# A change to a kernel

A Trainium2 kernel in raw Bass. Each change is traced through the code before it is run; then its result is given, and at the end why.

## The inputs

The reference program's inputs, by name, type and shape:

~~~text
L0_attn_x: float32 [4, 512, 128]
L0_attn_W_dq: float32 [64, 128]
L0_attn_W_uq: float32 [128, 64]
L0_attn_W_dkv: float32 [64, 128]
L0_attn_W_uk: float32 [128, 64]
L0_attn_W_uv: float32 [128, 64]
L0_attn_W_o: float32 [128, 128]
L0_ffn_router_w: float32 [128, 8]
L0_ffn_w0_kernel: float32 [8, 128, 688]
L0_ffn_w1_kernel: float32 [8, 128, 688]
L0_ffn_wo_kernel: float32 [8, 688, 128]
L1_attn_Wq: float32 [128, 128]
L1_attn_Wk: float32 [128, 128]
L1_attn_Wv: float32 [128, 128]
L1_attn_Wo: float32 [128, 128]
L1_attn_bo: float32 [128]
L1_ffn_Wr1: float32 [128, 32]
L1_ffn_br1: float32 [32]
L1_ffn_Wr2: float32 [32, 8]
L1_ffn_br2: float32 [8]
L1_ffn_Ws1: float32 [128, 512]
L1_ffn_bs1: float32 [512]
L1_ffn_Ws2: float32 [512, 128]
L1_ffn_bs2: float32 [128]
L1_ffn_We1: float32 [8, 128, 512]
L1_ffn_be1: float32 [8, 512]
L1_ffn_We2: float32 [8, 512, 128]
L1_ffn_be2: float32 [8, 128]
~~~

## The kernel

This version passes the check below. Parts that the changes do not touch are left out, as marked.

~~~python
from contextlib import ExitStack
import concourse.bass as bass
from concourse import mybir
F32 = mybir.dt.float32
F32R = mybir.dt.float32r
BF16 = mybir.dt.bfloat16
ALU = mybir.AluOpType
ACT = mybir.ActivationFunctionType
AX = mybir.AxisListType.X
P = 128
BATCH, SEQ, C = 4, 512, 128
TOK = BATCH * SEQ
TILES = TOK // P
QT = SEQ // P
BLOCKS = TOK // 512
EPS = 1e-5
G, E = 8, 8
GTOK = TOK // G
CAP = (int(2.0 * GTOK / E) + 3) // 4 * 4
HID0 = 688
HCH = -(-HID0 // P)
# ... lines 22 to 27 stand in the diff
E1 = E + 1
RH = C // 4
# ... lines 30 to 33 left out
NH = 16
HD = C // NH
KVL = 64
# ... lines 37 to 44 left out
MAX_SECOND = {0: 1, 2: 4, 4: 7, 7: 11}
WEIGH = [(kt, q, q + (SEQ - P * kt) // 2) for kt in range(QT) for q in (P * kt, P * kt + (SEQ - P * kt) // 2)][:5]
# ... lines 47 to 52 stand in the diff
CONST_N = 0
for _name, _n in CONST_PARTS:
    CONST_AT[_name] = (CONST_N, CONST_N + _n)
    CONST_N += _n
def constants():
    import numpy as np
    t = np.zeros((P, CONST_N), np.float32)
    def part(name):
        a, b = CONST_AT[name]
        return t[:, a:b]
# ... lines 63 to 76 stand in the diff
    part("k_one")[:, 0] = np.where((lane == MROW) | (lane == MROW + 1), 1.0, 0.0)
    return t
class Chain:
    def __init__(self, eng, sem):
        self.eng, self.sem, self.n, self.i, self.per = eng, sem, 0, None, 0
    def step(self, ins):
        self.need(self.mark(ins))
# ... lines 84 to 87 left out
    def need(self, n):
# ... lines 89 to 95 left out
def program(nc, a, const, out):
    ctx = ExitStack()
    with ctx:
        where = {}
        def sb(name, shape, dt=F32):
            where[name] = -(-nc.sbuf_base // 32) * 32
            return ctx.enter_context(nc.sbuf_tensor(name, shape, dt))
        def over(name, under, skip, shape, dt):
            return nc.alloc_sbuf_tensor_at(name, shape, dt, offset=where[under] + skip)
# ... lines 105 to 108 left out
        K = sb("consts", [P, CONST_N])
        def const_part(name):
            lo, hi = CONST_AT[name]
            return K[:, lo:hi]
        IDENT, IOTA = const_part("ident"), const_part("iota")
        REV, SLOT0 = const_part("rev"), const_part("slot0")
        Q_LO, K_LO, K_ONE = const_part("q_lo"), const_part("k_lo"), const_part("k_one")
        ident_b = sb("ident_b", [P, P], BF16)
        upper_b = sb("upper_b", [P, P], BF16)
        ones_b = sb("ones_b", [P, P], BF16)
        sel_b = sb("sel_b", [P, E * P], BF16)
        mask_qk_b = sb("mask_qk_b", [P, P], BF16)
        mask_kq_b = sb("mask_kq_b", [P, P], BF16)
        ones = sb("ones", [1, P])
        X = sb("X", [P, TILES, C])
        normed = sb("normed", [P, 2 * TOK])
        XN = normed[:, 0:TOK].rearrange("p (t c) -> p t c", t=TILES)
# ... lines 126 to 134 left out
        def tt(name):
            return sb(name, [P, TILES])
# ... lines 137 to 144 stand in the diff
        aarena = sb("aarena", [P, max(10 * SEQ, E1 * HID1)], F32R)
        at = [(2 * HID0 + HCH * C) * n for n in range(2)]
        w0_s = [warena[:, o:o + HID0] for o in at]
# ... lines 148 to 159 stand in the diff
        br1c = sb("br1c", [RH, 1])
        wr2 = sb("wr2", [RH + 1, E])
        be1c = sb("be1c", [P, E1, ICH])
        be2c = sb("be2c", [P, E1])
        u1 = sb("u1", [P, E1, HID1])
        d1 = sb("d1", [P, E1, ICH, C])
        u1l = over("u1_low", "u1", 0, [P, E1, HID1], F32R)
        d1l = over("d1_low", "d1", 0, [P, E1, ICH, C], F32R)
        u1h = over("u1_high", "aarena", 0, [P, E1, HID1], F32R)
        d1h = over("d1_high", "warena", 0, [P, E1, ICH, C], F32R)
        eo_f = eo[:, :, :, :].rearrange("p g e c -> p (g e c)")
        h1 = eo_f[0:RH + 1, 0:TOK]
        wpad = sb("wpad", [P, TILES, VW])
        wide_f = wide[:, :, :].rearrange("p t s -> p (t s)")
# ... lines 174 to 182 left out
        part, total = eo_f[:, TOK:TOK + 512], eo_f[:, TOK + 512:TOK + 1024]
        wT = eo_f[0:VW, TOK + 1024:TOK + 1024 + TOK // 2].bitcast(BF16)
        awk, at = {}, 0
# ... lines 186 to 192 stand in the diff
        wq_rep = sb("wq_rep", [P, NH, 4, HD])
        wk_rep = sb("wk_rep", [P, NH, 4, HD])
        wv = sb("wv", [C, C])
        wqkv = sb("wqkv", [P, 3 * C])
        woT1 = sb("woT1", [C, C])
# ... lines 198 to 216 left out
        hmax, hsum, hrec = [sb(n, [P, 4, NH]) for n in ("hmax", "hsum", "hrec")]
        pvs = sb("pvs", [P, 2, NH, HD])
# ... lines 219 to 224 stand in the diff
            sem(n) for n in "x_in const_in aw_in f0_in f1_in consts_up zeros_up x_out".split()]
        vec_self, act_self, pool_self = sem("vec_self"), sem("act_self"), sem("pool_self")
        prep_ps, prep_sb = sem("prep_ps"), sem("prep_sb")
# ... lines 228 to 234 stand in the diff
        MX = "qkv_ps qkv prod max sub ex pv_free pv o o_out rows ot_ps ot out_ps x"
        PH = [sems("f0a", F0), sems("at0", AT), sems("f0b", F0),
# ... lines 237 to 243 left out
        def head_products(u, slot, q0, q1):
            n = q1 - q0
            q4 = qk_t[:, slot, 0:C].rearrange("p (q d) -> p q d", q=NH)[:, q0:q1, :].unsqueeze(2).to_broadcast([P, n, NH, HD])
# ... lines 247 to 255 stand in the diff
                for part in range(2):
                    eng.dma_start(qs[j][MROW + part:MROW + part + 97:32, :].bitcast(F32), nm[:, part, :].bitcast(F32))\
# ... lines 258 to 267 stand in the diff
                sp.dma_start(w0_s[n], a["L0_ffn_w0_kernel"][e, :, :].rearrange("e m h -> m (e h)"))\
# ... lines 269 to 274 left out
                sp.dma_start(wo_s[n][0:HSZ[-1], HCH - 1, :], wo[HP * (HCH - 1):HID0, :]).then_inc(s[f"w_up{n}"], 16)
# ... lines 276 to 287 left out
            def mixing(s):
                with sp.Fori(0, BATCH) as i:
# ... lines 290 to 295 left out
                    rows = heads_d[bass.ds(i, 1), :, :, :].rearrange("b h s d -> (b h s d)")
# ... lines 297 to 307 left out
            sp.wait_ge(x_out, 64)
        @block.gpsimd
        def _(pool):
# ... lines 311 to 314 left out
            pool.memset(wk_rep[:, :, :, :], 0.0)
            pool.memset(wpad[:, :, :], 0.0).then_inc(zeros_up, 1)
# ... lines 317 to 328 stand in the diff
                    pool.tensor_copy(va[j][:, :, :, 0:HD],
                                     vtok[:, bass.ds(4 * b, 4), 4 * HD * j:4 * HD * (j + 1)]
# ... lines 331 to 361 left out
                def step(u, j, first=False, last=False):
                    if not last:
                        products(u + 1, (j + 1) % 4)
                    if not first:
                        weigh(u - 1, (j + 3) % 4)
                    less_max(u, j)
# ... lines 368 to 377 left out
            def bias_row(s):
# ... lines 379 to 389 stand in the diff
                    pool.wait_ge(s["silu"], k + 1)
                    pool.tensor_tensor(hid_l[:, k % RING, :], hid_f[:, k % RING, :],
                                       hid_h[:, k % RING, :].bitcast(F32), ALU.subtract).then_inc(s["rest_s"], 1)
                def add(i, e):
# ... lines 394 to 398 left out
                    pool.tensor_tensor(total if e == E - 1 else part, part, wout[:, e % 2, :], ALU.add).then_inc(s["sum"], 1)
# ... lines 400 to 412 left out
        def _(act):
# ... lines 414 to 425 left out
            act.dma_start(wr2[0:RH, :], a[f1 + "Wr2"]).then_inc(f1_in, 16)
            act.dma_start(wr2[RH:RH + 1, :], a[f1 + "br2"].rearrange("(o e) -> o e", o=1)).then_inc(f1_in, 16)
            act.dma_start(u1[:, 0:E, :], a[f1 + "We1"].rearrange("e c i -> c e i")).then_inc(f1_in, 16)
            act.dma_start(u1[:, E, :], a[f1 + "Ws1"]).then_inc(f1_in, 16)
            for e in range(E):
                act.dma_start(d1[:, e, :, :], a[f1 + "We2"][e].rearrange("(c p) o -> p c o", p=P)).then_inc(f1_in, 16)
            act.dma_start(d1[:, E, :, :], a[f1 + "Ws2"].rearrange("(c p) o -> p c o", p=P)).then_inc(f1_in, 16)
            def norm(s):
                act.wait_ge(ln["var"], s["half"] + 1)
                act.activation(std[:, :], std[:, :], ACT.Sqrt).then_inc(ln["std"], 1)
                for q in range(4):
# ... lines 437 to 457 stand in the diff
                        for c in range(HCH):
                            m = HSZ[c]
                            k = 2 * HCH * i + HCH * n + c
                            act.wait_ge(s["up"], k + 1)
                            act.wait_ge(s["hid"], k + 1)
                            act.activation(gel[0:m, c % 2, :], B[c % 2][0:m, :], ACT.Gelu_apprx_tanh)\
                               .then_inc(s["gelu"], 1)
# ... lines 465 to 476 stand in the diff
                    act.wait_ge(s["h1_ps"], q + 1)
# ... lines 478 to 519 left out
                def step(u, j, base, do):
                    n = base
                    for x in range(8):
                        kt, rp = x // 2, x % 2
                        q0 = P * kt
                        act.wait_ge(s["st"], 8 * u + x + 1)
                        act.activation(pt[:, kt, 2 * rp:2 * rp + 2, q0:SEQ], pairs[1 + rp][:, :, q0:SEQ],
                                       ACT.Exp, scale=SCALE).then_inc(s["exp"], 1)
                        if x in (0, 4) and "a" in do:
                            hi(n, x // 4)
                            n += 1
                        if x == 1 and "o" in do:
                            act.wait_ge(s["pv"], u)
                            act.activation(osb, B[7], ACT.Copy).then_inc(s["os"], 1)
                        if x == 2 and "m" in do:
                            max_hi(n, u + 1, (j + 1) % 4)
                            n += 1
# ... lines 537 to 552 left out
            def mixing(s):
# ... lines 554 to 579 left out
                for u in range(12, TILES):
                    if u + 2 < TILES:
                        evacuate(u + 2, (u + 2) % 4)
# ... lines 583 to 591 stand in the diff
        @block.vector
        def _(dve):
            ch = Chain(dve, vec_self)
            def bc(col, n=E):
# ... lines 596 to 638 stand in the diff
                ch.step(ins)
                for t in range(TILES):
                    ins = dve.bn_aggr(mv[:, t, :], stats[:, t, :])
                ch.step(ins)
                dve.tensor_scalar(std[:, :], mv[:, :, 1], EPS, None, ALU.add).then_inc(ln["var"], 1)
# ... lines 644 to 648 left out
                if s["split"] is not None:
                    for q in range(BLOCKS):
                        dve.wait_ge(ln["xt"], BLOCKS * s["half"] + q + 1)
                        cols = slice(512 * q, 512 * q + 512)
                        dve.tensor_tensor(XTL[:, cols], B[q % 2], XTH[:, cols].bitcast(F32), ALU.subtract)\
                           .then_inc(ln["xl"], 1)
            def softmax(s, bank):
# ... lines 656 to 658 left out
                dve.tensor_tensor(lg[:, :, :], lps, bc(top[:, :]), ALU.subtract).then_inc(s["shifted"], 1)
# ... lines 660 to 663 left out
            def first_max(src, gate, one_hot):
                ch.step(dve.tensor_reduce(gate[:, :], src[:, :, :], AX, ALU.max))
                ch.step(dve.tensor_tensor(eq[:, :, :], src[:, :, :], bc(gate[:, :]), ALU.is_equal))
# ... lines 667 to 701 stand in the diff
                       .then_inc(s["disp"], 1)
                with dve.Fori(0, E // 2) as i:
                    for n in range(2):
                        for c in range(HCH):
                            m = HSZ[c]
# ... lines 707 to 724 stand in the diff
                first_max(raw, gate1, m1)
                ch.step(dve.scalar_tensor_tensor(rest[:, :, :], m1[:, :, :], -2.0, raw[:, :, :], ALU.mult, ALU.add))
                first_max(rest, gate2, m2)
                dve.tensor_tensor(e2t[:, :], gate2[:, :], gate1[:, :], ALU.subtract).then_inc(s["dlt"], 1)
# ... lines 729 to 796 left out
                def split(n, u, j, k):
                    dve.wait_ge(s["a_full"], n + 1)
                    dve.wait_ge(s["a_hi"], 2 * u + k + 1)
                    dst, lo = ((qs, Q_LO), (ks, K_LO))[k]
                    dve.scalar_tensor_tensor(dst[j], qk_hi[:, k, :].bitcast(F32), lo, B[projected(n)], ALU.mult, ALU.add)\
                       .then_inc(s["a_free"], 1)
# ... lines 803 to 830 left out
                def step(u, b, j, base, do):
                    n = base
                    for x in range(8):
                        if "b" in do:
                            maxima(u + 2, (j + 2) % 4, MAX_FIRST[x])
                        if x == 7 and "o" in do:
                            heads_add(n - 1, u - 1, b if j else b - 1, (j + 3) % 4)
                        if x in (1, 5) and "a" in do:
                            split(n, u + 3, (j + 3) % 4, x // 4)
                            n += 1
                        if x == 3 and "m" in do:
                            max_lo(n, u + 1, (j + 1) % 4)
                            n += 1
                        if x == 6 and "o" in do:
                            heads_out(n, u - 1)
                            n += 1
                        if "b" in do and x in MAX_SECOND:
                            maxima(u + 2, (j + 2) % 4, MAX_SECOND[x])
# ... lines 849 to 870 left out
            def mixing(s):
# ... lines 872 to 881 left out
                def step(u, j, score=True, total=True, out=True):
                    summed = ch.n
                    if score:
                        dve.wait_ge(s["qkv"], u + 1)
                        made = ch.mark(dve.tensor_tensor(*head_products(u, j, 0, NH - POOL_HEADS), ALU.mult))
                    if out:
                        ch.need(summed)
                        inverse = ch.mark(dve.reciprocal(hrec[:, (j + 2) % 4, :], hsum[:, (j + 2) % 4, :]))
                        outputs(u - 2, (j + 2) % 4)
                    if score:
                        ch.need(made)
                        dve.wait_ge(s["prod"], u + 1)
                        p4 = prod[:, j % 2, :].rearrange("p (q k d) -> p q k d", q=NH, k=NH)
                        reduced = ch.mark(dve.tensor_reduce(sc_t[:, j, :, :], p4, AX, ALU.add))
                    if out:
                        ch.need(inverse)
                        divide(u - 2, (j + 2) % 4)
                    if score:
                        ch.need(reduced)
                        dve.tensor_reduce(hmax[:, j, :], sc_t[:, j, :, :], AX, ALU.max).then_inc(s["max"], 1)
                    if total:
                        dve.wait_ge(s["ex"], u)
                        ch.mark(dve.tensor_reduce(hsum[:, (j + 3) % 4, :], pr_t[:, (j + 3) % 4, :, :], AX, ALU.add))
# ... lines 905 to 921 left out
                step(16, 0, score=False)
# ... lines 923 to 970 stand in the diff
                    if t % 4 == 0 and t >= 8:
                        pe.wait_ge(ln["xt"], BLOCKS * s["half"] + t // 4 - 1)
                        if s["split"] is not None:
                            pe.wait_ge(ln["xl"], BLOCKS * s["split"] + t // 4 - 1)
                    ins = pe.transpose(B[(t // 4) % 2][:, P * (t % 4):P * (t % 4) + P], XN[:, t, :], IDENT)
                    if t % 4 == 3:
# ... lines 977 to 985 stand in the diff
                ins.then_inc(s["logits"], 1)
                def par(m, k):
                    return m.rearrange("p (g k) e -> p g k e", k=2)[:, :, k, :]
                pe.wait_ge(s["m1"], 1)
                ps = B[3][:, 0:TILES * E].rearrange("p (t e) -> p t e", e=E)
# ... lines 991 to 994 left out
                ps = B[4][:, 0:TILES * E].rearrange("p (t e) -> p t e", e=E)
# ... lines 996 to 1002 left out
                for g in range(G):
                    if g >= 2:
                        pe.wait_ge(s["ei"], g - 1)
# ... lines 1006 to 1013 stand in the diff
                        pe.wait_ge(s[f"w_up{n}"], 64 * i + 64)
                        xin = ei[:, bass.ds(2 * i + n, 1), :, :].rearrange("p e g c -> p (e g c)")
                        def down(c):
                            if c == 0:
                                pe.wait_ge(s["eo"], 2 * i + n + 1)
                            pe.wait_ge(s["hid"], 2 * HCH * i + HCH * n + c + 3)
# ... lines 1020 to 1023 left out
                        for c in range(HCH):
                            m = HSZ[c]
                            hc = slice(HP * c, HP * c + m)
                            pe.wait_ge(s["hid"], 2 * HCH * i + HCH * n + c + 1)
                            pe.matmul(B[c % 2][0:m, :], w0_s[n][:, hc], xin, start=True, stop=True)
                            pe.matmul(B[2 + c % 2][0:m, :], w1_s[n][:, hc], xin, start=True, stop=True)\
# ... lines 1030 to 1066 stand in the diff
                    pe.matmul(out, wh, xh, start=start, stop=False)
                    pe.matmul(out, wh, xl, start=False, stop=False)
                    return pe.matmul(out, wl, xh, start=False, stop=stop)
                for q in range(BLOCKS):
                    pe.wait_ge(ln["xt"], BLOCKS * s["half"] + q + 1)
                    pe.wait_ge(ln["xl"], BLOCKS * s["split"] + q + 1)
                    if q >= 2:
                        pe.wait_ge(s["h1"], q - 1)
                    cols = slice(512 * q, 512 * q + 512)
                    parts(B[4 + q % 2][0:RH, :], wr1_h[:, :], wr1_l[:, :], XTH[:, cols], XTL[:, cols]).then_inc(s["h1_ps"], 1)
                pe.wait_ge(s["ones_row"], 1)
                pe.wait_ge(s["h1"], BLOCKS)
# ... lines 1079 to 1081 left out
                def up(k, block, e, c):
                    if not (isinstance(k, int) and k < ICH):
                        pe.wait_ge(s["silu"], k - ICH + 1)
                    cols = bass.ds(512 * block, 512)
                    h = slice(P * c, P * c + P)
                    parts(B[c], u1h[:, e, h], u1l[:, e, h], XTH[:, cols], XTL[:, cols]).then_inc(s["up"], 1)
# ... lines 1088 to 1094 stand in the diff
                    if i == 2:
# ... lines 1096 to 1104 left out
                pe.wait_ge(s["silu"], BLOCKS * ICH)
# ... lines 1106 to 1120 left out
                def turn(i):
                    pe.wait_ge(s["sum"], (E - 1) * (i + 1))
                    if not (isinstance(i, int) and i == 0):
                        pe.wait_ge(s["x"], i)
                    for k in range(4):
                        ins = pe.transpose(B[5][:, P * k:P * k + P], total[:, P * k:P * k + P], IDENT)
                    ins.then_inc(s["out"], 1)
                def block(i, first=False, last=False):
                    for e in range(E):
                        for c in range(ICH):
# ... lines 1131 to 1136 left out
                            pe.wait_ge(s["rest"], E * ICH * i + ICH * e + c + 1)
# ... lines 1138 to 1146 left out
                block(BLOCKS - 1, last=True)
# ... lines 1148 to 1153 stand in the diff
                        pe.wait_ge(s["a_free"], n)
                    w = (wq_rep, wk_rep)[k][:, 4 * j:4 * j + 4, :, :].rearrange("p r s d -> p (r s d)")
                    pe.matmul(B[projected(n)], w, XT[:, bass.ds(SEQ * b, SEQ)], start=True, stop=True).then_inc(s["a_full"], 1)
# ... lines 1157 to 1168 left out
                def rows(u, j, g):
# ... lines 1170 to 1208 left out
                def step(u, b, j, base, do):
                    n = base
                    pe.wait_ge(s["a_free"], base)
                    pe.wait_ge(s["nm_dma"], 32 * (u + 1))
                    for x in range(8):
                        if "b" in do:
                            rows(u + 2, (j + 2) % 4, MAX_FIRST[x])
                        scores(u, j, x)
                        if x == 0 and "a" in do:
                            project(n, b + 1 if j else b, (j + 3) % 4, 0)
                            n += 1
                        if x == 2 and "m" in do:
                            max_rows(n, u + 1, (j + 1) % 4)
                            n += 1
                        if x == 4 and "a" in do:
                            project(n, b + 1 if j else b, (j + 3) % 4, 1)
                            n += 1
                        if x == 6 and "o" in do:
                            heads_turn(n, u - 1)
                            n += 1
                        if "b" in do and x in MAX_SECOND:
                            rows(u + 2, (j + 2) % 4, MAX_SECOND[x])
                        if x < 2 and "o" in do:
                            weigh(u - 1, (j + 3) % 4, *WEIGH_LAST[x])
                        if x > 2:
                            weigh(u, j, *WEIGH[x - 3])
# ... lines 1235 to 1258 left out
            def mixing(s):
# ... lines 1260 to 1273 left out
                for t in range(TILES):
                    pe.wait_ge(ln["xt"], BLOCKS * s["half"] + t // 4 + 1)
# ... lines 1276 to 1279 left out
                    if t in (9, 13):
# ... lines 1281 to 1290 stand in the diff
INPUTS = ["L0_attn_x", "L0_attn_W_dq", "L0_attn_W_uq", "L0_attn_W_dkv", "L0_attn_W_uk", "L0_attn_W_uv", "L0_attn_W_o",
# ... lines 1292 to 1295 left out
def kernel(**inputs):
# ... lines 1297 to 1306 left out
    const = nc.dram_tensor("in_const", (P, CONST_N), F32, kind="ExternalInput").ap()
# ... lines 1308 to 1311 left out
~~~

## The check

Each version is built for the chip and then run in the instruction-level simulator with its race detector on. The run must end, and the outputs must be finite and agree with the reference within bounds. A version can fail by a data race, a semaphore race, a deadlock, NaN or inf, wrong values, a read of memory that it has not written, or a refusal by the build. The simulator fills memory that was never written with NaN and refuses most reads of bytes that still belong to an earlier tile. The race detector takes semaphore waits and drains, with what follows from them, as order. Queue order serves between TensorE's matmuls and transposes, except in the row-tile case below; on another engine it does not order a compute instruction's write after an earlier compute instruction's read, whatever the distance. It also counts as data races, when nothing orders them, two engines on one PSUM bank and 32-partition quadrant, reads included; two matmuls from different row tiles of one tiling mode into one bank and quadrant; and two Pool instructions in which different Q7 cores both read or both write the same 16 partitions, the cores being counted from each operand's start partition. A wait on an engine's compute instruction covers its earlier compute instructions. Most reads of SBUF or PSUM bytes last written under another tensor's name are refused, padding included.

## Change 1, to the kernel above

~~~diff
--- before.py
+++ after.py
@@ -22,6 +22,8 @@
 HP = 8 * -(-HID0 // (8 * HCH))
 HSZ = [min(HP, HID0 - HP * c) for c in range(HCH)]
 SLOTS = E * CAP
+TURN = [2, 4]
+OUT0 = [2, 3, 4, 7]
 EP = SLOTS // P
 HID1 = 512
 ICH = HID1 // P
@@ -47,6 +49,7 @@
 WEIGH_LAST = [(QT - 2, SEQ - P, SEQ), (QT - 1, SEQ - P, SEQ)]
 VW = 32
 F1_LOADS = E + 7
+SPLITS = 2 * E1 + 1
 CONST_PARTS = [("ident", P), ("iota", SLOTS), ("upper", P), ("mask_qk", P), ("mask_kq", P),
                ("sel", E * P), ("rev", E), ("slot0", E), ("q_lo", 1), ("k_lo", 1), ("k_one", 1)]
 CONST_AT = {}
@@ -63,14 +66,14 @@
     row = np.arange(P)[:, None]
     col = np.arange(P)[None, :]
     part("ident")[:] = row == col
-    part("iota")[:] = np.arange(SLOTS)
+    part("iota")[:] = 1 + np.arange(SLOTS)
     part("upper")[:] = row < col
     part("mask_qk")[:] = np.where(col > row, NEG, 0.0)
     part("mask_kq")[:] = np.where(row > col, NEG, 0.0)
     for e in range(E):
         part("sel")[e:WPARTS * E:E, e * P:(e + 1) * P] = 1.0
     part("rev")[:] = E - np.arange(E)
-    part("slot0")[:] = CAP * np.arange(E)
+    part("slot0")[:] = 1 + CAP * np.arange(E)
     lane = np.arange(P) % 32
     part("q_lo")[:, 0] = np.where(lane // HD == 1, -1.0, 0.0)
     part("k_lo")[:, 0] = np.where(lane // HD == 2, -1.0, np.where((lane == MROW) | (lane == MROW + 1), 1.0, 0.0))
@@ -137,8 +140,8 @@
         lg, ex, raw, eq, key, m1, rest, m2, tmp8 = [te("r_" + n) for n in
                                                    "lg ex raw eq key m1 rest m2 tmp8".split()]
         m1_b, m1c_b, m2_b = te("r_m1b", BF16), te("r_m1cb", BF16), te("r_m2b", BF16)
-        top, sm, rs, km, gate1, gate2, val1, val2, slot1, slot2 = [tt("t_" + n) for n in
-                                                                   "top sm rs km gate1 gate2 val1 val2 slot1 slot2".split()]
+        top, sm, rs, km, gate1, gate2, slot1, slot2 = [tt("t_" + n) for n in
+                                                                   "top sm rs km gate1 gate2 slot1 slot2".split()]
         w1t, w2t, e2t, dent = [tt("t_" + n) for n in "w1 w2 e2 den".split()]
         rw = sb("rw", [P, E])
         warena = sb("warena", [P, max(2 * (2 * HID0 + HCH * C), E1 * HID1)])
@@ -148,12 +151,13 @@
         w1_s = [warena[:, o + HID0:o + 2 * HID0] for o in at]
         wo_s = [warena[:, o + 2 * HID0:o + 2 * HID0 + HCH * C].rearrange("p (c m) -> p c m", c=HCH) for o in at]
         wide = sb("wide", [P, TILES, SLOTS])
-        dsp = sb("dsp", [P, 2, SLOTS])
+        dsp = over("dsp", "aarena", 0, [P, 4, SLOTS], F32)
+        cmb = over("cmb", "aarena", 4 * 4 * SLOTS, [P, 4, SLOTS], F32)
+        cmb_tmp = over("cmb_tmp", "aarena", 4 * 8 * SLOTS, [P, 2, SLOTS], F32)
         ei = sb("ei", [P, E, G, CAP])
         eo = sb("eo", [P, G, E, CAP])
         gel = normed[:, 0:2 * 512].rearrange("p (k s) -> p k s", k=2)
         hid = normed[:, 2 * 512:(2 + HCH) * 512].rearrange("p (c s) -> p c s", c=HCH)
-        cmb_tmp = sb("cmb_tmp", [P, 2, SLOTS])
         wr1 = sb("wr1", [P, RH])
         wr1_h = sb("wr1_h", [P, RH], F32R)
         wr1_l = sb("wr1_l", [P, RH], F32R)
@@ -186,7 +190,7 @@
         for n, rows, cols in (("dq", KVL, C), ("uq", C, KVL), ("dkv", KVL, C), ("uk", C, KVL), ("uv", C, KVL),
                               ("o", C, C), ("q1", C, C), ("k1", C, C), ("v1", C, C), ("o1", C, C),
                               ("uqT", KVL, C), ("woT0", C, C), ("mqT", C, C), ("keffT", KVL, C), ("veff", KVL, C), ("be1_rows", E1 * ICH, P), ("be2_rows", E1, C)):
-            awk[n] = wide_f[0:rows, at:at + cols]
+            awk[n] = eo_f[0:rows, at:at + cols]
             at += cols
         uqT, woT0, mqT, keffT, veff, be1_rows, be2_rows = [awk[n] for n in
                                                           "uqT woT0 mqT keffT veff be1_rows be2_rows".split()]
@@ -219,6 +223,11 @@
         heads_d = nc.dram_tensor("heads_d", (BATCH, NH, SEQ, HD), F32).ap()
         orec = sb("orec", [P, 16])
         otmp = sb("otmp", [P, 16, HD])
+        prepared = [(uqT, KVL, C), (woT0, C, C), (wq_rep[:, :, 0:3, :], C, C), (mqT, C, C), (keffT, KVL, C), (veff, KVL, C),
+                    (wk_rep[:, :, 0:3, :], C, C), (wv[:, :], C, C)] + \
+                   [(wqkv[:, C * n:C * n + C], C, C) for n in range(3)] + \
+                   [(woT1[:, :], C, C), (be1c[:, :, :].rearrange("p e c -> p (e c)"), P, E1 * ICH), (be2c[:, :], P, E1)]
+        repeated = (2, 6)
         pairs = [ctx.enter_context(nc.psum_tensor(f"banks{n}", [P, 2, 512], F32)) for n in range(4)]
         B = [pairs[n // 2][:, n % 2, :] for n in range(8)]
         x_in, const_in, aw_in, f0_in, f1_in, consts_up, zeros_up, x_out = [
@@ -228,7 +237,7 @@
         ln = sems("ln", "var std xn xt_ps xt xl")
         split_h, split_l = sem("split_h"), sem("split_l")
         F0 = ("logits shifted ex m1 p1 m1c p2 gates disp disp_ps ei w_up0 w_up1 up gelu hid down eo cmb "
-              "eot_ps eot ct_ps ct out out_free")
+              "eot_ps eot ct_ps ct out x")
         F1 = ("ones_row h1_ps h1 logits shifted ex dlt e2 wpad wt_ps wt wb_ps wb up silu hi rest_s rest down shared "
               "wout sum out x")
         AT = ("v_ps v va a_full a_hi a_free qk mx_ps mx nm_hi nm nm_dma st exp pv os heads")
@@ -247,9 +256,11 @@
             k4 = qk_t[:, slot, C:2 * C].rearrange("p (k d) -> p k d", k=NH).unsqueeze(1).to_broadcast([P, n, NH, HD])
             return prod[:, slot % 2, :].rearrange("p (q k d) -> p q k d", q=NH, k=NH)[:, q0:q1, :, :], q4, k4
         def expert_weights(n):
-            if n < E1:
-                return u1[:, n, :], u1h[:, n, :], u1l[:, n, :]
-            return [w[:, n - E1, :, :].rearrange("p c o -> p (c o)") for w in (d1, d1h, d1l)]
+            if n == 0:
+                return wr1[:, :], wr1_h[:, :], wr1_l[:, :]
+            if n <= E1:
+                return u1[:, n - 1, :], u1h[:, n - 1, :], u1l[:, n - 1, :]
+            return [w[:, n - 1 - E1, :, :].rearrange("p c o -> p (c o)") for w in (d1, d1h, d1l)]
         def nm_dmas(eng, s, units):
             for u, j in units:
                 eng.wait_ge(s["nm"], u + 1)
@@ -258,10 +269,10 @@
                        .then_inc(s["nm_dma"], 16)
         @block.sync
         def _(sp):
-            sp.dma_start(K[:, :], const).then_inc(const_in, 16)
             xv = a["L0_attn_x"].rearrange("b (t p) c -> p (b t) c", p=P)
             for q in range(4):
                 sp.dma_start(X[:, 4 * q:4 * q + 4, :], xv[:, 4 * q:4 * q + 4, :]).then_inc(x_in, 16)
+            sp.dma_start(K[:, :], const).then_inc(const_in, 16)
             sp.dma_start(rw[:, :], a["L0_ffn_router_w"]).then_inc(f0_in, 16)
             def load_expert(s, n, e):
                 e = bass.ds(e, 1)
@@ -317,12 +328,13 @@
             def combine_rows(s):
                 pool.wait_ge(s["gates"], 1)
                 for t in range(TILES):
+                    if t >= 4:
+                        pool.wait_ge(s["ct_ps"], t - 3)
                     for n, (sl, gate) in enumerate(((slot1, gate1), (slot2, gate2))):
                         ins = pool.tensor_scalar(cmb_tmp[:, n, :], IOTA, sl[:, t:t + 1], gate[:, t:t + 1],
                                                  ALU.is_equal, ALU.mult)
                     ch.step(ins)
-                    ins = pool.tensor_tensor(wide[:, t, :], cmb_tmp[:, 0, :], cmb_tmp[:, 1, :], ALU.add)
-                    ins.then_inc(s["cmb"], 1)
+                    pool.tensor_tensor(cmb[:, t % 4, :], cmb_tmp[:, 0, :], cmb_tmp[:, 1, :], ALU.add).then_inc(s["cmb"], 1)
                     pool.wait_ge(s["cmb"], t + 1)
             def values(s):
                 def fill(b, j):
@@ -379,11 +391,11 @@
                 pool.wait_ge(ln["xt"], BLOCKS * s["half"] + 1)
                 pool.memset(h1[RH:RH + 1, :], 1.0).then_inc(s["ones_row"], 1)
             def split_weights():
-                for n in range(2 * E1):
+                for n in range(SPLITS):
                     full, hi, lo = expert_weights(n)
                     pool.wait_ge(split_h, n + 1)
                     pool.tensor_tensor(lo, full, hi.bitcast(F32), ALU.subtract).then_inc(split_l, 1)
-                pool.wait_ge(split_l, 2 * E1)
+                pool.wait_ge(split_l, SPLITS)
             def mixture1(s):
                 bias_row(s)
                 for k in range(BLOCKS * ICH):
@@ -437,21 +449,31 @@
                     act.wait_ge(ln["xt_ps"], BLOCKS * s["half"] + q + 1)
                     dst = XT if s["split"] is None else XTH
                     act.activation(dst[:, 512 * q:512 * q + 512], B[q % 2], ACT.Copy).then_inc(ln["xt"], 1)
-            def high_weights(first):
+            def high_weights():
                 act.wait_ge(f1_in, 16 * F1_LOADS)
-                for n in range(first, first + E1):
+                for n in range(SPLITS):
                     full, hi, _ = expert_weights(n)
                     act.activation(hi, full, ACT.Copy).then_inc(split_h, 1)
-            def mixture0(s, split):
+            def take(k):
+                dst, rows, cols = prepared[k]
+                act.wait_ge(prep_ps, k + 1)
+                src = B[k % 2][0:rows, 0:cols]
+                if k in repeated:
+                    src = src.rearrange("p (h d) -> p h d", h=NH).unsqueeze(2).to_broadcast([P, NH, 3, HD])
+                act.activation(dst, src, ACT.Copy).then_inc(prep_sb, 1)
+            def mixture0(s, first):
                 norm(s)
-                if split:
-                    high_weights(0)
                 act.wait_ge(s["shifted"], 1)
                 act.activation(ex[:, :, :], lg[:, :, :], ACT.Exp).then_inc(s["ex"], 1)
+                if first:
+                    act.wait_ge(zeros_up, 1)
                 for g in range(G):
                     act.wait_ge(s["disp_ps"], g + 1)
                     act.activation(ei[:, :, g, :], B[5 + g % 2].rearrange("p (e c) -> p e c", e=E), ACT.Copy)\
                        .then_inc(s["ei"], 1)
+                    if first:
+                        for k in range(2 * g, min(2 * g + 2, len(prepared))):
+                            take(k)
                 act.sem_inc(s["eo"], 1)
                 with act.Fori(0, E // 2) as i:
                     for n in range(2):
@@ -465,12 +487,12 @@
                         act.wait_ge(s["down"], 2 * i + n + 1)
                         act.activation(eo[:, :, bass.ds(2 * i + n, 1), :].rearrange("p g e c -> p g (e c)"),
                                        B[4].rearrange("p (g c) -> p g c", g=G), ACT.Copy).then_inc(s["eo"], 1)
-                if split:
-                    high_weights(E1)
                 for g in range(G):
                     act.wait_ge(s["eot_ps"], g + 1)
                     act.activation(ei[:, g, :, :].rearrange("p a b -> p (a b)"), B[g % 2], ACT.Copy)\
                        .then_inc(s["eot"], 1)
+                if not first:
+                    high_weights()
             def mixture1(s):
                 norm(s)
                 for q in range(BLOCKS):
@@ -583,9 +605,9 @@
                     exponentials(u, u % 4)
                 turned(BATCH - 2)
                 turned(BATCH - 1)
-            mixture0(PH[0], False)
+            mixture0(PH[0], True)
             attention(PH[1])
-            mixture0(PH[2], True)
+            mixture0(PH[2], False)
             mixture1(PH[3])
             mixing(PH[4])
             mixture1(PH[5])
@@ -596,43 +618,13 @@
                 return col.unsqueeze(2).to_broadcast([P, TILES, n])
             def bce(row):
                 return row.unsqueeze(1).to_broadcast([P, TILES, E])
-            dve.wait_ge(const_in, 16)
-            dve.tensor_copy(ident_b[:, :], IDENT)
-            dve.tensor_copy(upper_b[:, :], const_part("upper"))
-            dve.tensor_copy(sel_b[:, :], const_part("sel"))
-            dve.tensor_copy(mask_qk_b[:, :], const_part("mask_qk"))
-            dve.tensor_copy(mask_kq_b[:, :], const_part("mask_kq")).then_inc(consts_up, 1)
-            def prep():
-                dve.wait_ge(zeros_up, 1)
-                k = 0
-                def take(dst, rows, cols):
-                    nonlocal k
-                    dve.wait_ge(prep_ps, k + 1)
-                    dve.tensor_copy(dst, B[k % 2][0:rows, 0:cols]).then_inc(prep_sb, 1)
-                    k += 1
-                def rep(dst):
-                    nonlocal k
-                    dve.wait_ge(prep_ps, k + 1)
-                    for cp in range(3):
-                        ins = dve.tensor_copy(dst[:, :, cp, :], B[k % 2][:, 0:C].rearrange("p (h d) -> p h d", h=NH))
-                    ins.then_inc(prep_sb, 1)
-                    k += 1
-                take(uqT, KVL, C)
-                take(woT0, C, C)
-                rep(wq_rep)
-                take(mqT, C, C)
-                take(keffT, KVL, C)
-                take(veff, KVL, C)
-                rep(wk_rep)
-                take(wv[:, :], C, C)
-                for n in range(3):
-                    take(wqkv[:, C * n:C * n + C], C, C)
-                take(woT1[:, :], C, C)
-                take(be1c[:, :, :].rearrange("p e c -> p (e c)"), P, E1 * ICH)
-                take(be2c[:, :], P, E1)
-                dve.wait_ge(f1_in, 16 * F1_LOADS)
-                ch.step(dve.tensor_copy(wr1_h[:, :], wr1[:, :]))
-                dve.tensor_tensor(wr1_l[:, :], wr1[:, :], wr1_h[:, :].bitcast(F32), ALU.subtract).then_inc(prep_sb, 1)
+            def tables():
+                dve.wait_ge(const_in, 16)
+                dve.tensor_copy(ident_b[:, :], IDENT)
+                dve.tensor_copy(upper_b[:, :], const_part("upper"))
+                dve.tensor_copy(sel_b[:, :], const_part("sel"))
+                dve.tensor_copy(mask_qk_b[:, :], const_part("mask_qk"))
+                dve.tensor_copy(mask_kq_b[:, :], const_part("mask_kq")).then_inc(consts_up, 1)
             def norm(s):
                 for t in range(TILES):
                     ins = dve.bn_stats(stats[:, t, :], X[:, t, :])
@@ -667,35 +659,37 @@
                 ch.step(dve.tensor_tensor(key[:, :, :], eq[:, :, :], bce(REV), ALU.mult))
                 ch.step(dve.tensor_reduce(km[:, :], key[:, :, :], AX, ALU.max))
                 ch.step(dve.tensor_tensor(one_hot[:, :, :], key[:, :, :], bc(km[:, :]), ALU.is_equal))
-            def slots(ps, one_hot, val, slot):
-                ch.step(dve.tensor_scalar(eq[:, :, :], ps, float(CAP), None, ALU.is_lt))
-                ch.step(dve.tensor_tensor(one_hot[:, :, :], one_hot[:, :, :], eq[:, :, :], ALU.mult))
+            def kept(ps, one_hot):
+                ch.step(dve.scalar_tensor_tensor(one_hot[:, :, :], ps, float(CAP), one_hot[:, :, :], ALU.is_lt, ALU.mult))
+            def slots(ps, one_hot, slot):
                 ch.step(dve.tensor_tensor(tmp8[:, :, :], ps, bce(SLOT0), ALU.add))
                 ch.step(dve.tensor_tensor(tmp8[:, :, :], tmp8[:, :, :], one_hot[:, :, :], ALU.mult))
-                ch.step(dve.tensor_reduce(slot[:, :], tmp8[:, :, :], AX, ALU.add))
-                ch.step(dve.tensor_reduce(val[:, :], one_hot[:, :, :], AX, ALU.add))
-                ch.step(dve.scalar_tensor_tensor(slot[:, :], slot[:, :], -1.0, val[:, :], ALU.add, ALU.add))
-            def mixture0(s):
+                return dve.tensor_reduce(slot[:, :], tmp8[:, :, :], AX, ALU.add)
+            def mixture0(s, first):
                 norm(s)
+                if first:
+                    tables()
+                dve.sem_inc(s["hid"], 2)
                 softmax(s, B[2])
                 first_max(raw, gate1, m1)
-                ch.step(dve.tensor_tensor(tmp8[:, :, :], raw[:, :, :], m1[:, :, :], ALU.mult))
-                ch.step(dve.tensor_tensor(rest[:, :, :], raw[:, :, :], tmp8[:, :, :], ALU.subtract))
+                ch.step(dve.scalar_tensor_tensor(rest[:, :, :], m1[:, :, :], 0.5, raw[:, :, :], ALU.is_lt, ALU.mult))
                 first_max(rest, gate2, m2)
                 dve.tensor_copy(m1_b[:, :, :], m1[:, :, :])
                 dve.tensor_copy(m2_b[:, :, :], m2[:, :, :]).then_inc(s["m1"], 1)
                 dve.wait_ge(s["p1"], 1)
-                slots(B[3][:, 0:TILES * E].rearrange("p (t e) -> p t e", e=E), m1, val1, slot1)
+                places = B[3][:, 0:TILES * E].rearrange("p (t e) -> p t e", e=E)
+                kept(places, m1)
                 dve.tensor_copy(m1c_b[:, :, :], m1[:, :, :]).then_inc(s["m1c"], 1)
-                dve.tensor_tensor(gate1[:, :], gate1[:, :], val1[:, :], ALU.mult).then_inc(s["hid"], 2)
-                dve.wait_ge(s["hid"], 2)
+                ch.step(slots(places, m1, slot1))
                 dve.wait_ge(s["p2"], 1)
-                slots(B[4][:, 0:TILES * E].rearrange("p (t e) -> p t e", e=E), m2, val2, slot2)
-                dve.tensor_tensor(gate2[:, :], gate2[:, :], val2[:, :], ALU.mult).then_inc(s["gates"], 1)
+                places = B[4][:, 0:TILES * E].rearrange("p (t e) -> p t e", e=E)
+                kept(places, m2)
+                slots(places, m2, slot2).then_inc(s["gates"], 1)
+                dve.wait_ge(s["gates"], 1)
                 for t in range(TILES):
-                    d = t % 2
-                    if t >= 2:
-                        dve.wait_ge(s["disp_ps"], t // 2)
+                    d = t % 4
+                    if t >= 4:
+                        dve.wait_ge(s["disp_ps"], t // 2 - 1)
                     dve.tensor_scalar(dsp[:, d, :], IOTA, slot1[:, t:t + 1], None, ALU.is_equal).then_inc(s["disp"], 1)
                     dve.wait_ge(s["disp"], 2 * t + 1)
                     dve.scalar_tensor_tensor(dsp[:, d, :], IOTA, slot2[:, t:t + 1], dsp[:, d, :], ALU.is_equal, ALU.add)\
@@ -707,18 +701,19 @@
                             dve.wait_ge(s["gelu"], 2 * HCH * i + HCH * n + c + 1)
                             dve.tensor_tensor(hid[0:m, c, :], gel[0:m, c % 2, :], B[2 + c % 2][0:m, :], ALU.mult)\
                                .then_inc(s["hid"], 1)
-                for t in range(TILES):
-                    dve.wait_ge(s["ct_ps"], t + 1)
-                    dve.tensor_copy(dsp_ct[t % 2], B[2 + t % 2]).then_inc(s["ct"], 1)
-                    if t % 4 == 3:
-                        add_half(s, t // 4, B[4 + (t // 4) % 2])
-            dsp_ct = [dsp[:, 0, :], dsp[:, 1, :]]
+                            if c in TURN:
+                                k = TURN.index(c)
+                                dve.wait_ge(s["ct_ps"], 4 * i + 2 * n + k + 1)
+                                dve.tensor_copy(wide[:, bass.ds(4 * i + 2 * n + k, 1), :].rearrange("p t s -> p (t s)"),
+                                                B[5 + k]).then_inc(s["ct"], 1)
+                for q in range(BLOCKS):
+                    add_half(s, q, B[OUT0[q]])
             def add_half(s, q, ps):
                 dve.wait_ge(s["out"], q + 1)
                 xq = X[:, 4 * q:4 * q + 4, :].rearrange("p t c -> p (t c)")
                 ins = dve.scalar_tensor_tensor(xq, ps, 0.5, xq, ALU.mult, ALU.add)
-                ins.then_inc(s["out_free"], 1)
-                dve.wait_ge(s["out_free"], q + 1)
+                ins.then_inc(s["x"], 1)
+                dve.wait_ge(s["x"], q + 1)
             def mixture1(s):
                 norm(s)
                 softmax(s, B[4])
@@ -923,48 +918,37 @@
                 step(17, 1, score=False, total=False)
                 add_out(BATCH - 1)
                 dve.wait_ge(s["x"], BATCH)
-            prep()
             dve.wait_ge(x_in, 64)
-            mixture0(PH[0])
+            mixture0(PH[0], True)
             attention(PH[1])
-            mixture0(PH[2])
+            mixture0(PH[2], False)
             mixture1(PH[3])
             mixing(PH[4])
             mixture1(PH[5])
         @block.tensor
         def _(pe):
             pe.wait_ge(const_in, 16)
-            pe.wait_ge(aw_in, 16 * 15)
-            pe.wait_ge(zeros_up, 1)
-            pe.wait_ge(consts_up, 1)
-            def prep():
-                k = 0
-                def give(need, rows, cols, lhsT=None, rhs=None, tr=None):
-                    nonlocal k
+            w = awk
+            gives = [(0, None, w["uq"]), (0, None, w["o"]),
+                     (1, w["dq"], uqT),
+                     (2, uqT, w["dq"]),
+                     (4, w["uk"], mqT),
+                     (4, w["uv"], woT0),
+                     (5, w["dkv"], keffT),
+                     (6, w["dkv"], veff),
+                     (7, None, w["q1"]), (8, None, w["k1"]), (9, None, w["v1"]), (10, None, w["o1"]),
+                     (11, None, be1_rows), (12, None, be2_rows)]
+            def give(k):
+                need, lhsT, rhs = gives[k]
+                _, rows, cols = prepared[k]
+                if need > 0:
                     pe.wait_ge(prep_sb, need)
-                    o = B[k % 2][0:rows, 0:cols]
-                    if tr is not None:
-                        ins = pe.transpose(o, tr, IDENT[0:tr.shape[0], 0:tr.shape[0]])
-                    else:
-                        ins = pe.matmul(o, lhsT, rhs, start=True, stop=True)
-                    ins.then_inc(prep_ps, 1)
-                    k += 1
-                w = awk
-                give(0, KVL, C, tr=w["uq"])
-                give(0, C, C, tr=w["o"])
-                give(1, C, C, lhsT=w["dq"], rhs=uqT)
-                give(2, C, C, lhsT=uqT, rhs=w["dq"])
-                give(4, KVL, C, lhsT=w["uk"], rhs=mqT)
-                give(4, KVL, C, lhsT=w["uv"], rhs=woT0)
-                give(5, C, C, lhsT=w["dkv"], rhs=keffT)
-                give(6, C, C, lhsT=w["dkv"], rhs=veff)
-                give(7, C, C, tr=w["q1"])
-                give(8, C, C, tr=w["k1"])
-                give(9, C, C, tr=w["v1"])
-                give(10, C, C, tr=w["o1"])
-                give(11, P, E1 * ICH, tr=be1_rows)
-                give(12, P, E1, tr=be2_rows)
-                pe.wait_ge(prep_sb, 15)
+                o = B[k % 2][0:rows, 0:cols]
+                if lhsT is None:
+                    ins = pe.transpose(o, rhs, IDENT[0:rhs.shape[0], 0:rhs.shape[0]])
+                else:
+                    ins = pe.matmul(o, lhsT, rhs, start=True, stop=True)
+                ins.then_inc(prep_ps, 1)
             def norm(s):
                 for t in range(TILES):
                     pe.wait_ge(ln["xn"], TILES * s["half"] + t + 1)
@@ -977,9 +961,10 @@
                         ins.then_inc(ln["xt_ps"], 1)
             def xt_tile(t):
                 return XT[:, P * t:P * t + P]
-            def mixture0(s):
+            def mixture0(s, first):
                 norm(s)
                 pe.wait_ge(f0_in, 16)
+                pe.wait_ge(consts_up, 1)
                 for t in range(TILES):
                     pe.wait_ge(ln["xt"], BLOCKS * s["half"] + t // 4 + 1)
                     ins = pe.matmul(B[2][:, E * t:E * t + E], xt_tile(t), rw[:, :], start=True, stop=True)
@@ -1006,8 +991,13 @@
                     for k in range(2):
                         t = 2 * g + k
                         pe.wait_ge(s["disp"], 2 * t + 2)
-                        ins = pe.matmul(B[5 + g % 2], XN[:, t, :], dsp[:, k, :], start=(k == 0), stop=(k == 1))
+                        ins = pe.matmul(B[5 + g % 2], XN[:, t, :], dsp[:, t % 4, :], start=(k == 0), stop=(k == 1))
                     ins.then_inc(s["disp_ps"], 1)
+                    if first:
+                        if g == 0:
+                            pe.wait_ge(aw_in, 16 * 15)
+                        for k in range(2 * g, min(2 * g + 2, len(gives))):
+                            give(k)
                 pe.wait_ge(s["ei"], G)
                 with pe.Fori(0, E // 2) as i:
                     for n in range(2):
@@ -1030,37 +1020,35 @@
                               .then_inc(s["up"], 1)
                             if c >= 2:
                                 down(c - 2)
+                            if c in TURN:
+                                k = TURN.index(c)
+                                pe.wait_ge(s["cmb"], 4 * i + 2 * n + k + 1)
+                                for ep in range(EP):
+                                    ins = pe.transpose(B[5 + k][:, P * ep:P * ep + P], cmb[:, 2 * n + k, P * ep:P * ep + P], IDENT)
+                                ins.then_inc(s["ct_ps"], 1)
                         down(HCH - 2)
                         down(HCH - 1)
                 pe.wait_ge(s["eo"], E + 1)
-                for g in range(G):
+                pe.wait_ge(s["ct"], TILES)
+                def slots_turn(g):
                     if g >= 2:
                         pe.wait_ge(s["eot"], g - 1)
                     for ep in range(EP):
                         ins = pe.transpose(B[g % 2][:, P * ep:P * ep + P], eo[:, g, 2 * ep:2 * ep + 2, :].rearrange("p e c -> p (e c)"), IDENT)
                     ins.then_inc(s["eot_ps"], 1)
-                pe.wait_ge(s["eot"], G)
-                def turn(t):
-                    pe.wait_ge(s["cmb"], t + 1)
-                    if t >= 2:
-                        pe.wait_ge(s["ct"], t - 1)
-                    for ep in range(EP):
-                        ins = pe.transpose(B[2 + t % 2][:, P * ep:P * ep + P], wide[:, t, P * ep:P * ep + P], IDENT)
-                    ins.then_inc(s["ct_ps"], 1)
-                turn(0)
-                for t in range(TILES):
-                    pe.wait_ge(s["ct"], t + 1)
-                    if t % 4 == 0 and t >= 8:
-                        pe.wait_ge(s["out_free"], t // 4 - 1)
-                    for ep in range(EP):
-                        ins = pe.matmul(B[4 + (t // 4) % 2][:, P * (t % 4):P * (t % 4) + P],
-                                        dsp[:, t % 2, P * ep:P * ep + P],
-                                        ei[:, t // 2, :, :].rearrange("p a b -> p (a b)")[:, P * ep:P * ep + P],
-                                        start=(ep == 0), stop=(ep == EP - 1))
-                    if t % 4 == 3:
-                        ins.then_inc(s["out"], 1)
-                    if t + 1 < TILES:
-                        turn(t + 1)
+                slots_turn(0)
+                for g in range(G):
+                    if g + 1 < G:
+                        slots_turn(g + 1)
+                    pe.wait_ge(s["eot"], g + 1)
+                    for t in (2 * g, 2 * g + 1):
+                        for ep in range(EP):
+                            ins = pe.matmul(B[OUT0[t // 4]][:, P * (t % 4):P * (t % 4) + P],
+                                            wide[:, t, P * ep:P * ep + P],
+                                            ei[:, g, :, :].rearrange("p a b -> p (a b)")[:, P * ep:P * ep + P],
+                                            start=(ep == 0), stop=(ep == EP - 1))
+                        if t % 4 == 3:
+                            ins.then_inc(s["out"], 1)
             def mixture1(s):
                 norm(s)
                 def parts(out, wh, wl, xh, xl, start=True, stop=True):
@@ -1088,7 +1076,7 @@
                 def down(bank, ring, e, c):
                     return parts(bank, d1h[:, e, c, :], d1l[:, e, c, :], hid_h[:, ring, :], hid_l[:, ring, :],
                                  start=(c == 0), stop=(c == ICH - 1))
-                pe.wait_ge(split_l, 2 * E1)
+                pe.wait_ge(split_l, SPLITS)
                 for c in range(ICH):
                     up(c, 0, E, c)
                 for i in range(BLOCKS):
@@ -1148,6 +1136,7 @@
                 turn(BLOCKS - 1)
             def attention(s):
                 norm(s)
+                pe.wait_ge(prep_sb, len(gives))
                 pe.wait_ge(ln["xt"], BLOCKS * (s["half"] + 1))
                 def project(n, b, j, k):
                     if not (isinstance(n, int) and n < 6):
@@ -1281,10 +1270,9 @@
                         project((t - 9) // 4)
                 project(BATCH - 2)
                 project(BATCH - 1)
-            prep()
-            mixture0(PH[0])
+            mixture0(PH[0], True)
             attention(PH[1])
-            mixture0(PH[2])
+            mixture0(PH[2], False)
             mixture1(PH[3])
             mixing(PH[4])
             mixture1(PH[5])
~~~

### Trace

1. The diff, in order.
 - `TURN`, `OUT0`, `SPLITS = 19` are new. `iota` and `slot0` become 1-based, and `val1`/`val2` go.
 - `dsp` (4 slots), `cmb` (4) and `cmb_tmp` (2) move over `aarena`. `awk` moves from `wide` to `eo_f`.
 - `prepared` and `repeated` are new, and `out_free` becomes `x`. `expert_weights(0)` is now `wr1`/`wr1_h`/`wr1_l`.
 - SP loads X before K.
 - Pool writes a ring of `cmb`, and its split loop runs 19 times.
 - ACT takes the prepared weights between `ei` copies. `high_weights()` moves to the end of the second `mixture0`.
 - DVE loses `prep`, gains `tables`, has shorter slot arithmetic, and copies `wide` from B[5], B[6] inside the expert loop.
 - PE runs `give` inside dispatch, turns `cmb` inside the expert loop, and writes outputs to banks 2, 3, 4, 7. It waits `prep_sb >= 14` in attention and `split_l >= 19` in `mixture1`.

2. Space of the overlays. CAP = 64, SLOTS = 512. `aarena` holds max(5120, 4608) words = 20480 bytes. `dsp` takes 0..8192, `cmb` 8192..16384, `cmb_tmp` 16384..20480: an exact fit. `awk` has 14 parts of 128 columns and three of 64, so 1984 columns against 4096 in `eo_f`. Both fit.

3. Are slot numbers still right? A kept token gives ps + 1 + 64e, matched by an iota of 1..512. A dropped one gives 0, which matches nothing, so masking the gate is not needed. `kept` computes (ps < 64) * one_hot, and `rest` computes (m1 < 0.5) * raw. Same values as before. Each operand pair has at most one PSUM tensor.

4. Dispatch ring. DVE at t=4 waits `disp_ps >= 1` (tiles 0, 1 read); at t=7 it waits 2, covering tile 3; at t=15 it waits 6, covering tile 11. PE reads `dsp[:, t % 4]`. The ring is ordered.

5. Does `give`/`take` deadlock or overwrite a bank? PE issues gives 2g, 2g+1 after dispatch g, and ACT takes the same pair after `ei` g.
 - g=0: no waits on `prep_sb`. g=1: give 2 needs 1, give 3 needs 2. g=2: gives 4 and 5 need 4. g=6: gives 12, 13 need 11, 12, and g=5 ended at 12.
 - Bank k%2 was last read by take k-2, and every stated need is at least k-1. Operand `uqT` is take 0 (need 1), `mqT` take 3 (need 4), `keffT` take 4 (need 5), `veff` take 5 (need 6).
 - PE then waits `ei >= 8`; ACT's takes 12 and 13 precede its eighth `ei`, so B[0], B[1] are free for the experts.
 - ACT's `zeros_up` wait puts its writes into `wq_rep` and `wk_rep` after Pool's memsets of them.

6. `awk` in `eo`: ACT's first `eo` copy waits `down`, which follows all gives on PE. No clash.

7. Expert loop, HCH = 6. At i=0, n=0, c=2 PE waits `cmb >= 1` and writes B[5]; at c=4 it waits 2 and writes B[6]. DVE waits `ct_ps` 1 and 2 after its c=2 and c=4 products.
 - Is B[5] free for n=1, c=2? PE has waited `hid >= 9`; the initial 2 makes this product 7, which DVE issues after both previous `wide` copies. At i=3, n=1 the waits are `cmb` 15 and 16.
 - Pool at t=4 waits `ct_ps >= 1`, at t=15 waits 12, so `cmb[t % 4]` has been read. PE's product waits do not depend on the current copy, so nothing cycles.

8. Output. PE waits `eo >= 9` and `ct >= 16` before reading `wide` and reusing banks. B[0]/B[1] turns at g>=2 wait `eot >= g-1`. Banks 2, 3, 4, 7 are each written once, so `out_free` is not missed; the next norm's `xn` follows DVE's `x` additions.

9. Can `u1h` overwrite `dsp` or `cmb` while they are in use? ACT runs `high_weights()` after `eot_ps >= 8`; PE reached that after `cmb >= 16` and all turns. The weights in `warena` were also read by then. The overlay is ordered. The place where Pool calls `split_weights` is left out.

10. The removed DVE `prep` ended with `wr1_h` and `wr1_l`, published by `prep_sb` 15, for which PE waited. Who orders them now?
 - `wr1_h`: ACT writes it in `high_weights`, before its norm copies of PH[3]. PE's `pe.wait_ge(ln["xt"], ...)` waits on a later ACT instruction and covers it.
 - `wr1_l`: Pool writes it with `pool.tensor_tensor(lo, full, hi.bitcast(F32), ALU.subtract).then_inc(split_l, 1)` at n=0, after `split_h >= 1`.

11. PE's first read is in the q loop of `mixture1`: `parts(B[4 + q % 2][0:RH, :], wr1_h[:, :], wr1_l[:, :], ...)`. Before it stand `ln["xt"]` (ACT), `ln["xl"]` (DVE) and, from q=2, `s["h1"]`. `pe.wait_ge(split_l, SPLITS)` comes only after that loop, and so does `ones_row`, Pool's next signal.

12. Does some chain still carry Pool's write? PE's last Pool wait is `cmb >= 16`, but the wr1 split needs `split_h` 1, raised after `eot_ps` 8, which is after that wait. ACT's `high_weights` and norm never wait on `split_l`. DVE's printed norm waits on `xt` for XTL and has no Pool wait. Five norm lines on DVE are left out; the printed surroundings place only the step from `std` to `xn` there, and no printed line gives Pool a part in it. So no printed chain orders Pool's write of `wr1_l` before PE's read.

13. Would timing hide it? Pool's first subtraction is small and ACT still has 18 copies ahead, so the value is likely there. The overview page of the Trainium skill says engines run in parallel and synchronize only through semaphores; distance in time gives no order, and the detector counts waits.

14. Weighing. Ring, bank and overlay accesses close. The one fault found is Pool's write of `wr1_l` against TensorE's read in the first `mixture1`, unordered because the `split_l` wait stands after the router matmuls. Values would probably be right, so the expected first failure is a data race report. The left-out norm and Pool call lines are the remaining doubt.

Verdict before the run: it fails with a data race (chance of passing: 9 in 100).

### Result

The version failed with a data race.

~~~text
RaceCondition: Single-core race (core 0)
READ(ones_b) without proper synchronization with prior op WRITE(ones_b) which is Pool instruction #5, but this READ is only synchronized with Pool instructions through #4.
Prior Instruction I-298 :  PL Memset out=[dt.bfloat16@ones_b_set:[[128, 128], [1, 128]]] mode=Const constant=16256 
Current Instruction I-5425 :  PE Matmult out=[dt.float32@banks1_set+520:[[1024, 128], [16, 8], [1, 8]]] in=[dt.bfloat16@r_m1b_set:[[128, 128], [16, 8], [1, 8]], dt.bfloat16@ones_b_set:[[128, 128], [1, 128]]] start_tensor_calc=False stop_tensor_calc=True tile_size=(128, 128) tile_position=(0, 0)  update:S[f0a_p1]++1
~~~

## Trying a fix

The message pairs Pool's memset of `ones_b` (Pool instruction #5) with a TensorE matmul that reads `ones_b` and raises `f0a_p1`, so it is in the first `mixture0`. TensorE is synchronized with Pool only through #4. Before the change, TensorE waited `zeros_up >= 1` at its start; the diff deletes that wait and restores only `consts_up`, a DVE signal. ACT's new `zeros_up` wait stands after the softmax and publishes nothing TensorE needs before this matmul. The memset is likely in left-out lines before the `wpad` memset that raises `zeros_up`. TensorE needs that wait before its counting matmuls; DVE, whose own wait also went, then inherits it through `p1`. The same slip exists for `wr1_l`, as steps 11 and 12 found: it needs `split_l >= 1` before the router loop.

~~~diff
--- before.py
+++ after.py
@@ -966,4 +966,5 @@
                 pe.wait_ge(f0_in, 16)
                 pe.wait_ge(consts_up, 1)
+                pe.wait_ge(zeros_up, 1)
                 for t in range(TILES):
                     pe.wait_ge(ln["xt"], BLOCKS * s["half"] + t // 4 + 1)
@@ -1056,4 +1057,5 @@
                     pe.matmul(out, wh, xl, start=False, stop=False)
                     return pe.matmul(out, wl, xh, start=False, stop=stop)
+                pe.wait_ge(split_l, 1)
                 for q in range(BLOCKS):
                     pe.wait_ge(ln["xt"], BLOCKS * s["half"] + q + 1)
~~~

The `zeros_up` wait covers Pool's earlier memsets, and `split_l >= 1` covers its first subtraction, which writes `wr1_l`. Neither signal depends on later TensorE work in the printed lines, so no cycle is expected, and both counts stay valid in later calls. The remaining risk is a fault hidden behind the first: an initial value in `aarena` that `dsp` or `cmb` now overwrites, or an ordering in the left-out Pool and norm lines. Success is the likelier outcome. Chance of passing: 79 in 100.

The patched version passed the check.

The run confirms that the two waits together satisfy the check, not that each was needed; the patched version was not run on a chip. Both cure missing order. "restores only `consts_up`" is too narrow: the diff also puts back `aw_in`, inside dispatch. The place of the `ones_b` memset was a guess at left-out lines. `zeros_up` now also precedes the router matmuls, giving up their possible overlap with Pool's memsets.

## Why change 1 failed

The rule is the check's: waits and drains make order, and a wait on an engine's compute instruction covers its earlier compute instructions. Before the change TensorE's opening waits gave that order, ahead of `prep()`.

`consts_up` comes from DVE's `tables()` and says nothing about Pool. TensorE reaches the counting matmuls through `m1`, whose chain uses ACT's `ex`, issued before ACT's own `zeros_up` wait.

A chip is exposed too: the Trainium skill's architecture overview says engines synchronize only through semaphores, so TensorE could read `ones_b` before Pool's memset lands and get wrong slot counts.

The trace in hindsight. The outcome was forecast rightly, but by another cause than the one reported. Steps 10 to 14 decided it, on Pool's `wr1_l` against the router matmuls. The patched version adds a wait at that place, and the printed code supports the fault, but no run reports it. The reported fault was missed: step 10 lists only "`prep_sb` 15, for which PE waited" and leaves out TensorE's deleted `zeros_up` wait, as step 1's list of the diff does, while step 5 credits ACT's `zeros_up` wait without asking who else needed it. Steps 8 and 12 leaned on left-out norm lines, and step 9 left Pool's call site open; the passing run reports no fault there.

To carry over. When start-up work moves and an engine's opening waits are deleted, list each deleted wait per engine and find every buffer it covered and check that the order still holds before that engine's first access to it, read or write. A wait moved to another engine helps only if the reader's chain passes through it.
